# A change to a kernel

A Trainium2 kernel in raw Bass. Each change is traced through the code before it is run; then its result is given, and at the end why.

## The inputs

From the reference program:

~~~python
kernel_name = 'mk_gnn_ffn_d4_gnn_r64_41c606'
~~~

The reference program's inputs, by name, type and shape:

~~~text
x: float32 [128, 512]
src: int32 [2048]
dst: int32 [2048]
edge_weight: float32 [2048]
L0_gnn_emb_1: float32 [512, 128]
L0_gnn_emb_2: float32 [512, 128]
L0_gnn_alpha_p: float32 [1]
L0_gnn_beta_p: float32 [1]
L0_ffn_Wg: float32 [512, 8]
L0_ffn_W1: float32 [8, 512, 1024]
L0_ffn_b1: float32 [8, 1024]
L0_ffn_W2: float32 [8, 1024, 512]
L0_ffn_b2: float32 [8, 512]
L1_gnn_eps: float32 []
L1_gnn_W1: float32 [512, 512]
L1_gnn_b1: float32 [512]
L1_gnn_W2: float32 [512, 512]
L1_gnn_b2: float32 [512]
L1_gnn_gamma: float32 [512]
L1_gnn_beta: float32 [512]
L1_ffn_Wr: float32 [512, 8]
L1_ffn_br: float32 [8]
L1_ffn_W1: float32 [8, 512, 32]
L1_ffn_b1: float32 [8, 32]
L1_ffn_W2: float32 [8, 32, 512]
L1_ffn_b2: float32 [8, 512]
L2_gnn_gate_W: float32 [512, 4]
L2_gnn_gate_b: float32 [4]
L2_gnn_Wl: float32 [4, 2, 512, 512]
L2_gnn_bl: float32 [4, 2, 512]
L2_gnn_Wr: float32 [4, 2, 512, 512]
L2_ffn_rw: float32 [7, 512]
L2_ffn_rb: float32 [7]
L2_ffn_w1: float32 [8, 512, 2048]
L2_ffn_b1: float32 [8, 2048]
L2_ffn_w2: float32 [8, 2048, 512]
L2_ffn_b2: float32 [8, 512]
L3_gnn_Wq: float32 [512, 512]
L3_gnn_Wk: float32 [512, 512]
L3_gnn_Wv: float32 [512, 512]
L3_gnn_Wo: float32 [512, 512]
L3_gnn_ln1_g: float32 [512]
L3_gnn_ln1_b: float32 [512]
L3_gnn_ln2_g: float32 [512]
L3_gnn_ln2_b: float32 [512]
L3_gnn_W1: float32 [512, 32]
L3_gnn_b1: float32 [32]
L3_gnn_W2: float32 [32, 512]
L3_gnn_b2: float32 [512]
L3_ffn_gate_w: float32 [8, 512]
L3_ffn_w1: float32 [8, 1024, 512]
L3_ffn_w2: float32 [8, 512, 1024]
L3_ffn_sg_gate: float32 [1024, 512]
L3_ffn_sg_up: float32 [1024, 512]
L3_ffn_sg_down: float32 [512, 1024]
~~~

## The kernel

This version passes the check below. Parts that the changes do not touch are left out, as marked.

~~~python
from contextlib import ExitStack
import concourse.bass as bass
from concourse import mybir
P = 128
D = 512
KC = D // P
NE = 2048
EC = NE // P
RAW_SLOTS = 8
SPLIT_SLOTS = 4
WIDE_SLOTS = 4
BRIDGE = {"l0g": 0, "l0f": 11, "l1g": 9, "l1f": 35, "l2g": 20, "l2f": 23, "l3g": 11, "l3f": 3}
# ... lines 13 to 20 left out
DK = D // HEADS
# ... lines 22 to 56 left out
COL_HALVES = [slice(0, D // 2), slice(D // 2, D)]
# ... lines 58 to 81 left out
def gnn_ffn_kernel(nc, A, out):
    with ExitStack() as ctx:
        def sb(name, shape, dt=F32):
            return ctx.enter_context(nc.sbuf_tensor(name, shape, dt))
# ... lines 86 to 88 left out
        def sm(name):
            if name not in named:
                named[name] = ctx.enter_context(nc.semaphore("s_" + name))
            return named[name]
# ... lines 93 to 96 left out
        XN = sb("XN", [P, D])
        XT = sb("XT", [P, KC, P])
# ... lines 99 to 108 left out
        affine = sb("affine", [P, 4, D])
        side = sb("side", [P, KC, 256])
        b2 = sb("b2", [33, D])
        brow = sb("brow", [65, D])
        ones = sb("ones", [65, P])
        sel_all = sb("sel_all", [P, E8, P], F32R)
        iota_t = sb("iota_t", [P, P])
        ident = sb("ident", [P, P])
# ... lines 117 to 122 left out
        mat_a = sb("mat_a", [P, P])
# ... lines 124 to 126 left out
        ends = sb("ends", [P, 2, EC])
        st_halves = sb("st_halves", [P, 15])
        wg0 = sb("wg0", [P, KC, E8])
        wr1 = sb("wr1", [P, KC, E8])
        wg2 = sb("wg2", [P, KC, E4])
# ... lines 132 to 138 stand in the diff
        gates = sb("gates", [P, 16])
        gT = sb("gT", [E8, P])
        row = sb("row", [P, 8, E8])
        st = sb("st", [P, 9])
        mv = sb("mv", [P, 2])
        rstd = sb("rstd", [P, 2])
# ... lines 145 to 152 left out
        weight_hot = affine[:].rearrange("p c n -> p (c n)").rearrange("p (k n) -> p k n", n=P)
        diag = agg1
        mat_1 = c_ds
        mat_3 = mat_a
# ... lines 157 to 162 left out
        pre = [bank("pre0"), bank("pre1")]
        tp = bank("tp")
        y = [bank("y0"), bank("y1")]
        wt = [bank("wt0"), bank("wt1")]
        ms = bank("ms")
# ... lines 168 to 182 left out
        def wait_rounded(engine, g, quarters=4, it=None):
            engine.wait_ge(w_hi_ready, at(4 * g + quarters, 32, it))
        def wait_split(engine, g, quarters=4, it=None):
# ... lines 186 to 191 left out
        def wide_loads(queue, name):
            for s in range(WIDE_SLOTS):
                e, part = divmod(s, 2 if name[:2] == "L0" else 4)
                queue.dma_start(bias_wide[:, s], A[name][e, part * D:(part + 1) * D].partition_broadcast(P)).then_inc(
# ... lines 196 to 198 left out
        def _(sp):
            sp.dma_start(ends_i[:].rearrange("p n k -> p (n k)"), A["edges"]).then_inc(sm("edges_in"), 16)
            sp.dma_start(side[:], A["L0_gnn_emb"]).then_inc(sm("emb_in"), 16)
            sp.dma_start(scal[:], A["scalars"].partition_broadcast(P)).then_inc(sm("scal_in"), 16)
            def small(dst, src, sem):
                sp.dma_start(dst, src).then_inc(sm(sem), 16)
            def early_loads(g):
                if g == 3:
                    wide_loads(sp, "L0_ffn_b1")
                    for e in range(WIDE_SLOTS // 2, E8):
                        small(l0_bias_row(e), A["L0_ffn_b1"][e:e + 1, :], "l0_bias_in")
                    for top in (0, E8):
                        small(l2g_raw[top:top + E8, :], A["L2_gnn_bl"].rearrange("e l n -> (e l) n"), "bl_in")
                    small(wg0[:], A["L0_ffn_Wg"], "wg0_in")
                if g == 5:
                    small(b2[0:E8, :], A["L0_ffn_b2"], "b2_l0")
# ... lines 215 to 217 left out
                if g == RAW_SLOTS:
                    small(wr1[:], A["L1_ffn_Wr"], "routers_in")
                    small(wg2[:], A["L2_gnn_gate_W"], "routers_in")
                    small(rwT[:, 0, :, 0:7], A["L2_ffn_rw"], "routers_in")
                    small(rwT[:, 1], A["L3_ffn_gate_w"], "routers_in")
                    small(rbias[:, 0, :], A["L1_ffn_br"].partition_broadcast(P), "rbias_in")
                    small(rbias[:, 1, 0:E4], A["L2_gnn_gate_b"].partition_broadcast(P), "rbias_in")
                    small(rbias[:, 2, 0:7], A["L2_ffn_rb"].partition_broadcast(P), "rbias_in")
                    for i, name in enumerate(("L1_gnn_b1", "L1_gnn_b2")):
                        small(brow[32 * i:32 * i + 1, :], A[name].rearrange("(a n) -> a n", a=1), "brow_in")
                    small(brow[64:65, 0:E8 * H1], A["L1_ffn_b1"].rearrange("(a e) n -> a (e n)", a=1), "brow_in")
# ... lines 229 to 236 stand in the diff
            def load(g, it=None):
                if it is None and g <= RAW_SLOTS + 2:
                    early_loads(g)
                if g >= RAW_SLOTS or it is not None:
                    wait_split(sp, g - RAW_SLOTS, 4, it)
                sp.dma_start(raw[:, g % RAW_SLOTS].rearrange("p c n -> p (c n)"),
                             A["chunks"][at(g, RAW_SLOTS, it)]).then_inc(landed[g % RAW_SLOTS], 16)
# ... lines 244 to 249 left out
            for g in range((2 + turns) * RAW_SLOTS, CHUNKS):
                if g == G_L3G:
                    sp.wait_ge(widened, L2F.widened + L2F.n - WIDE_SLOTS)
                    for i, name in enumerate(("L3_gnn_ln1_g", "L3_gnn_ln1_b", "L3_gnn_ln2_g", "L3_gnn_ln2_b")):
                        small(affine[:, i], A[name].partition_broadcast(P), "affine_l3")
                    sp.wait_ge(sm("seed"), nth("seed", "l2f"))
                    small(b2[0:32, :], A["L3_gnn_W2"], "l3_small_in")
# ... lines 257 to 259 left out
            sp.dma_start(out[:, COL_HALVES[0]], X[:, COL_HALVES[0]]).then_inc(sm("out_written"), 16)
            sp.wait_ge(y_summed, L3F.summed + L3F.n // 2)
            sp.dma_start(out[:, COL_HALVES[1]], X[:, COL_HALVES[1]]).then_inc(sm("out_written"), 16)
            sp.wait_ge(sm("out_written"), 32)
        @block.gpsimd
        def _(pool):
            n = [0]
            def link(ins):
                n[0] += 1
                ins.then_inc(sm("pool_link"), 1)
                pool.wait_ge(sm("pool_link"), n[0])
            link(pool.memset(ident[:], 0.0))
            link(pool.affine_select(out=ident[:], in_=ident[:], compare_op=ALU.not_equal, fill=1.0, base=0,
# ... lines 273 to 277 left out
            def inv_std(tag):
                pool.wait_ge(sm("var"), nth("var", tag))
                pool.tensor_tensor(rstd[:, 1:2], mv[:, 1:2], mhalf[:], ALU.pow).then_inc(sm("rstd"), 1)
            inv_std("l0g")
            pool.wait_ge(sm("src_ready"), EC)
            link(pool.memset(tri[:], 1.0))
# ... lines 284 to 290 stand in the diff
            pool.affine_select(out=half[:, 1:2], in_=half[:, 1:2], compare_op=ALU.is_gt, fill=-1.0, base=8,
                               pattern=[[0, 1]], channel_multiplier=-1).then_inc(sm("half"), 1)
            def widen(pipe, s):
                e, part = divmod(s, pipe.U if pipe.U == 4 else 2)
                bias_row = l0_bias_row(e) if pipe is L0F else l2_bias_row(e)
# ... lines 296 to 301 left out
            for tag in NORMED[1:]:
                inv_std(tag)
                pipe = {"l0f": L0F, "l2f": L2F}.get(tag)
                if pipe is not None:
# ... lines 306 to 309 left out
                    pool.wait_ge(sm("rstd"), nth("rstd", tag))
# ... lines 311 to 315 left out
        def _(act):
            def small(dst, src, sem):
                act.dma_start(dst, src).then_inc(sm(sem), 16)
            small(X[:], A["x"], "x_in")
            def round_chunk(g, it=None):
# ... lines 321 to 325 left out
                act.activation(w_hi[:, g % SPLIT_SLOTS], raw[:, g % RAW_SLOTS], ACT.Copy).then_inc(w_hi_ready, 4)
            def round_half(g, first):
# ... lines 328 to 331 left out
                act.activation(w_hi[:, g % SPLIT_SLOTS, part], raw[:, g % RAW_SLOTS, part], ACT.Copy).then_inc(
# ... lines 333 to 336 left out
            def plain_x(tag, ready):
                for part in range(2):
                    act.wait_ge(sm(ready), half_of(ready, tag, part))
                    copy_turned(part, XT).then_inc(sm("xt32"), 1)
# ... lines 341 to 346 left out
            def round_turned(ready, bank_ap, dst, done):
                act.wait_ge(sm(ready), 1)
                act.activation(dst, bank_ap[:].rearrange("p (c n) -> p c n", n=P), ACT.Copy).then_inc(sm(done), 1)
# ... lines 350 to 353 left out
            def pipeline(pipe, after0):
# ... lines 355 to 374 left out
                def activate(s, it=None):
                    act.wait_ge(chunk_done, at(pipe.chunk(s) + 1, 8, it))
                    if pipe.lead == 0:
                        act.activation(h[:, s % 2], pre[s % 2][:], pipe.act).then_inc(h_ready, 1)
                    else:
                        if s == 0:
                            act.wait_ge(sm("rstd"), nth("rstd", pipe.tag))
                        act.activation(h[:, s % 2], pre[s % 2][:], pipe.act, scale=rstd[:, 1:2]).then_inc(
                            sm("gate_ready") if s < pipe.lead else h_ready, 1)
                def high_turned(s, it=None):
                    act.wait_ge(h_turned, at(pipe.turned + s, 4, it))
                    act.activation(hT_hi[:, (s - 1) % 2], tp[:].rearrange("p (c n) -> p c n", n=P),
                                   ACT.Copy).then_inc(hT_hi_ready, 1)
# ... lines 388 to 399 left out
            def seed_bias(pipe, s, it=None):
# ... lines 401 to 406 left out
                act.activation(pre[s % 2][:], bias_wide[:, s % WIDE_SLOTS], ACT.Copy).then_inc(bias_seeded, 1)
            def weigh_hots(ks):
                for k in ks:
                    act.wait_ge(sm("dst_ready"), k + 1)
                    act.activation(weight_hot[:, k], dst_hot[:, k], ACT.Copy, scale=edge_weight[:, k:k + 1]).then_inc(
# ... lines 412 to 418 left out
            for i, scale in enumerate((-1.0, 1.0)):
                act.wait_ge(sm("l0g_x12"), i + 1)
                act.activation(h[:, 0, i * P:(i + 1) * P], pre[i][:, 0:P], ACT.Copy, scale=scale).then_inc(
# ... lines 422 to 429 left out
            act.activation(w_hi[:, 0, 0:2], raw[:, 0, 0:2], ACT.Copy).then_inc(w_hi_ready, 2)
            act.wait_ge(sm("l0g_vT"), 1)
            act.activation(h[:, 1, 0:P], ms[:, 0:P], ACT.Copy).then_inc(sm("l0g_vTs"), 1)
            act.activation(w_hi[:, 0, 2:4], raw[:, 0, 2:4], ACT.Copy).then_inc(w_hi_ready, 2)
# ... lines 434 to 439 left out
            act.activation(c_sd[:], y[1][:, 0:P], ACT.Copy).then_inc(sm("c_sd"), 1)
# ... lines 441 to 449 left out
            act.activation(bias_hl[0:16, :], l2g_raw, ACT.Copy).then_inc(sm("bias_hi"), 1)
            act.activation(l2g_raw, l2g_raw, ACT.Copy, scale=half[:, 0:1]).then_inc(sm("bias_hi"), 1)
            for e in range(WIDE_SLOTS // 4, 4):
                small(l2_bias_row(e), A["L2_ffn_b1"][e:e + 1, :], "l2_bias_in")
            small(b2[0:E8, :], A["L1_ffn_b2"], "b2_l1")
            round_x("l1g", False)
            for part, cols in enumerate(COL_HALVES):
# ... lines 457 to 460 left out
                act.activation(h[:, 0, cols], (y[1], pre[0])[part][:, 0:D // 2], ACT.Relu).then_inc(sm("l1g_h"), 1)
# ... lines 462 to 464 left out
            round_chunk(G_L1G + 3)
            plain_x("l1f", "xt")
            act.wait_ge(sm("l1f_hT"), 1)
            act.activation(h[:, 1, 0:2 * P], tp[:, 0:2 * P], ACT.Copy).then_inc(sm("l1f_hTs"), 1)
            act.activation(iota_t[:], c_ds[:], ACT.Relu, scale=-1.0, bias=1.0).then_inc(sm("unlinked"), 1)
# ... lines 470 to 475 stand in the diff
            small_done = sm("l1f_done")
            act.wait_ge(small_done, 2)
            for e in range(4, E8):
                small(l2_bias_row(e), A["L2_ffn_b1"][e:e + 1, :], "l2_bias_in")
            small(b2[0:E8, :], A["L2_ffn_b2"], "b2_l2")
            round_x("l2g", True)
            round_turned("l2g_xagg", y[0], aggT_hi[:, 0], "l2g_xagghi")
            def round_agg(s):
                act.wait_ge(sm("l2g_agg"), s)
                act.activation(aggT_hi[:, agg_slot(s - 1)], wt[0][:].rearrange("p (c n) -> p c n", n=P),
                               ACT.Copy).then_inc(sm("l2g_agg_hi"), 1)
            g = G_L2G
            for s in range(E4 + 2):
                if s < E4:
# ... lines 490 to 492 left out
                    act.activation(h[:, s % 2], pre[s % 2][:], ACT.Relu).then_inc(sm("l2g_h"), 1)
# ... lines 494 to 496 left out
                if 1 <= s <= E4:
                    act.wait_ge(sm("l2g_turned"), s)
                    act.activation(hT_hi[:, (s - 1) % 2], tp[:].rearrange("p (c n) -> p c n", n=P), ACT.Copy).then_inc(
# ... lines 500 to 502 left out
                if s >= 2:
# ... lines 504 to 508 left out
                    if s == E4 + 1:
                        for part, cols in enumerate(COL_HALVES):
# ... lines 511 to 514 left out
                            act.activation(weighted[:, s % 2 * D + cols.start:s % 2 * D + cols.stop],
                                           (y[s % 2], ms)[part][:, 0:D // 2], ACT.Relu, scale=gates[:, s - 2:s - 1]).then_inc(
# ... lines 517 to 540 left out
            act.activation(h[:, 0], pre[0][:], ACT.Copy, scale=row[:, 7, 5:6]).then_inc(sm("l3g_q"), 1)
            act.wait_ge(chunk_done, G_L3G + 2)
            for cols in COL_HALVES:
                act.activation(h[:, 1, cols], pre[1][:, cols], ACT.Copy, scale=rstd[:, 1:2]).then_inc(sm("l3g_k"), 1)
            act.wait_ge(sm("l3g_qT"), 1)
            act.activation(scratch[:, 2 * D:3 * D], tp[:], ACT.Copy).then_inc(sm("l3g_qTs"), 1)
# ... lines 547 to 554 left out
            act.activation(values[:, :, 0:DK], y[0][:].rearrange("p (h d) -> p h d", d=DK), ACT.Copy,
                           scale=rstd[:, 1:2]).then_inc(
                sm("l3g_v"), 1)
            exp_half(1)
            round_half(G_L3F, 2)
            round_halves("l3g_aT", hT_hi[:, 0], "l3g_aThi")
            round_half(G_L3F + 1, 0)
            round_half(G_L3F + 1, 2)
            round_half(G_L3F + 2, 0)
# ... lines 564 to 570 stand in the diff
            pipeline(L3F, lambda: exp_logits("l3f", E8))
        @block.tensor
        def _(pe):
            def product(g, dst, xs_hi, xs_lo, start, stop, it=None, seeded=False, low=None, high=None, between=None):
                hi, lo = w_hi[:, g % SPLIT_SLOTS], w_lo[:, g % SPLIT_SLOTS]
# ... lines 576 to 578 left out
                for i, (xs, ws, k) in enumerate(passes):
# ... lines 580 to 587 left out
                    last = pe.matmul(dst, xs[:, k], ws[:, k], start=start and i == 0,
                                     stop=stop and i == len(passes) - 1, skip_group_check=seeded)
                last.then_inc(chunk_done, 1)
            def product_halves(g, dsts, xs_hi, xs_lo, start, stop, low, first_done=None, high=None, between=None):
# ... lines 592 to 595 left out
                for part, cols in enumerate(COL_HALVES):
                    for i, (xs, ws, k) in enumerate(passes):
# ... lines 598 to 605 left out
                        last = pe.matmul(dsts[part][:, 0:D // 2], xs[:, k], ws[:, k, cols], start=start and i == 0,
                                         stop=stop and i == len(passes) - 1)
                    if part == 0 and first_done is not None:
                        last.then_inc(first_done, 1)
                last.then_inc(chunk_done, 1)
            def turn(dst, src, done, n=KC):
                for c in range(n):
                    last = pe.transpose(dst[:, c * P:(c + 1) * P], src[:, c * P:(c + 1) * P], ident[:])
                last.then_inc(done, 1)
            def turn_half(src, part, done):
                for c in range(2):
                    col = (2 * part + c) * P
                    last = pe.transpose(turned[part][:, c * P:(c + 1) * P], src[:, col:col + P], ident[:])
                last.then_inc(done, 1)
            def keep_clock(n):
                for _ in range(n):
                    pe.transpose(wt[1][:, 0:P], ident[:], ident[:])
# ... lines 623 to 627 left out
            def logits(tag, w, E):
                for c in range(KC):
                    if c % 2 == 0:
                        pe.wait_ge(sm("xt32"), half_of("xt32", tag, c // 2))
                    last = pe.matmul(ms[:, 0:E], XT[:, c], w[:, c, 0:E], start=c == 0, stop=c == KC - 1)
                last.then_inc(sm("logits"), 1)
            def turn_gates(tag, n):
                pe.wait_ge(sm("gates"), nth("gates", tag))
                pe.transpose(ms[0:n, 0:P], gates[:, 0:n], ident[:]).then_inc(sm("gT"), 1)
# ... lines 637 to 639 left out
            def pipeline(pipe, router, seeded, between=None):
                def step(s, it=None):
# ... lines 642 to 682 left out
                    if s == 3 and seeded:
                        seed(pipe.tag, wt[0][:]).then_inc(sm("seed"), 1)
# ... lines 685 to 710 left out
            for i in range(2):
                for c in range(KC):
                    last = pe.matmul(pre[i][:, 0:P], side[:, c, i * P:(i + 1) * P], XT[:, c],
                                     start=c == 0, stop=c == KC - 1)
                last.then_inc(sm("l0g_x12"), 1)
            weighted_edges(range(3, HOTS_AHEAD))
            pe.wait_ge(sm("l0g_x12s"), 2)
            pe.matmul(ms[:, 0:P], h[:, 0, 0:P], h[:, 0, P:2 * P], start=True, stop=True).then_inc(sm("l0g_sim"), 1)
# ... lines 719 to 726 left out
            pe.transpose(ms[:, 0:P], mat_b[:], ident[:]).then_inc(sm("l0g_vT"), 1)
# ... lines 728 to 730 left out
            pe.matmul(tp[:, 0:P], mat_a[:], v_T, start=True, stop=True).then_inc(sm("l0g_zT"), 1)
            pe.wait_ge(sm("l0g_diag"), 1)
            pe.matmul(wt[1][:, 0:P], v_T, diag[:], start=True, stop=False)
# ... lines 734 to 736 left out
            pe.matmul(wt[1][:, 0:P], agg2[:], mat_1[:], start=False, stop=True).then_inc(sm("l0g_m3"), 1)
# ... lines 738 to 742 left out
            for bank_ap, cols in zip((wt[0], tp), COL_HALVES):
# ... lines 744 to 746 left out
            def graph_matrices(s):
                if s == L0F.n:
                    pe.wait_ge(sm("c_sd"), 1)
                    pe.transpose(ms[:, 0:P], c_sd[:], ident[:]).then_inc(sm("c_dsT"), 1)
            turn_x("l0f")
# ... lines 752 to 758 stand in the diff
            pe.wait_ge(sm("x_left"), 1)
            pe.matmul(y[1][:, 0:D // 2], ones[0:1, :], brow[0:1, COL_HALVES[0]], start=True, stop=False)
            pe.wait_ge(y_summed, L0F.summed + L0F.n // 2)
            pe.matmul(pre[0][:, 0:D // 2], ones[0:1, :], brow[0:1, COL_HALVES[1]], start=True, stop=False)
            pe.wait_ge(sm("agg1"), 1)
            keep_clock(BRIDGE["l1g"])
            for part in range(2):
                pe.wait_ge(sm("xn"), half_of("xn", "l1g", part))
                for c in range(2):
                    col = (2 * part + c) * P
                    last = pe.matmul(turned[part][:, c * P:(c + 1) * P], XN[:, col:col + P], agg1[:], start=True,
                                     stop=True)
                last.then_inc(sm("xt"), 1)
# ... lines 772 to 774 left out
            product_halves(G_L1G, (y[1], pre[0]), x_hi, x_lo, False, True, (sm("xlo"), half_of("xlo", "l1g", 1)),
                           sm("l1g_up_left"), (sm("xhi"), half_of("xhi", "l1g", 0)), lambda: turn_l1g(0))
            def down(part, rows):
# ... lines 778 to 788 left out
                for k in ks:
                    last = pe.matmul(dst, hT_lo[:, 0, k], w_hi[:, i, k, cols], start=False, stop=k == KC - 1)
# ... lines 791 to 801 left out
            for c in range(KC):
                last = pe.matmul(pre[0][:, 0:256], XT[:, c], side[:, c], start=False, stop=c == KC - 1)
            last.then_inc(sm("l1f_pre"), 1)
            pe.wait_ge(sm("agg2_rows"), 1)
            pe.transpose(wt[0][:, 0:P], mat_a[:], ident[:]).then_inc(sm("agg2T"), 1)
# ... lines 807 to 811 left out
            for bank_ap, cols in zip(y, COL_HALVES):
                pe.matmul(bank_ap[:, 0:D // 2], gT[:], b2[0:E8, cols], start=True, stop=False)
            pe.wait_ge(sm("l1f_hTs"), 1)
            pe.wait_ge(sm("l1f_w2"), 16)
            for bank_ap, cols in zip(y, COL_HALVES):
                for c in range(2):
# ... lines 818 to 823 stand in the diff
                last = pe.matmul(y[0][:, c * P:(c + 1) * P], XN[:, c * P:(c + 1) * P], agg2[:], start=True, stop=True)
            last.then_inc(sm("l2g_xagg"), 1)
            g = G_L2G
            pe.wait_ge(sm("bl_split"), 1)
            pe.wait_ge(sm("sel_all"), 1)
            for s in range(E4 + 2):
                if s < E4:
                    pe.matmul(pre[s % 2][:], sel_all[:, 2 * s], bias_hl[:], start=True, stop=False)
                    product(g, pre[s % 2][:], x_hi, x_lo, False, False, low=(sm("xlo"), half_of("xlo", "l2g", 1)),
# ... lines 833 to 835 left out
                    product(g + 1, pre[s % 2][:], aggT_hi[:, 0], aggT_lo[:, 0], False, True, low=(sm("l2g_xagglo"), 1))
# ... lines 837 to 839 left out
                if 1 <= s <= E4:
# ... lines 841 to 846 left out
                    for c in range(KC):
                        last = pe.matmul(wt[0][:, c * P:(c + 1) * P], hs[:, c * P:(c + 1) * P], agg2[:], start=True,
                                         stop=True)
                    last.then_inc(sm("l2g_agg"), 1)
# ... lines 851 to 885 left out
            for part in range(2):
                pe.wait_ge(sm("l3g_k"), part + 1)
                for c in range(2):
                    col = (2 * part + c) * P
                    last = pe.transpose(k_turned[part][:, c * P:(c + 1) * P], h[:, 1, col:col + P], ident[:])
                last.then_inc(sm("l3g_kT"), 1)
            def scores():
                pe.wait_ge(sm("l3g_qTs"), 1)
                for j in range(HEADS // 2):
                    if j % 2 == 0:
                        pe.wait_ge(sm("l3g_kTs"), j // 2 + 1)
                    for p in range(2):
                        rows = slice(p * DK, (p + 1) * DK)
                        last = pe.matmul(scored[p][:, j * P:(j + 1) * P],
                                         scratch[rows, 2 * D + j * P:2 * D + (j + 1) * P],
                                         scratch[rows, 3 * D + j * P:3 * D + (j + 1) * P], start=False, stop=True,
                                         skip_group_check=True)
                last.then_inc(sm("l3g_scores"), 1)
            product(G_L3G + 2, y[0][:], x_hi, x_lo, True, True, between=scores)
            def turn_exps(p):
                pe.wait_ge(sm("l3g_exp"), p + 1)
                for j in range(HEADS // 2):
                    i = 4 * p + j
                    last = pe.transpose((tp, y[1])[p][:, j * P:(j + 1) * P], scratch[:, i * P:(i + 1) * P], ident[:])
                last.then_inc(sm("l3g_pT"), 1)
            probs_T = side[:].rearrange("p c n -> p (c n)")
            def weigh_values(p):
                pe.wait_ge(sm("l3g_pTs"), p + 1)
                for j in range(HEADS // 2):
                    i, hd = 4 * p + j, 2 * j + p
                    last = pe.matmul(pre[p][:, j * (DK + 1):(j + 1) * (DK + 1)], probs_T[:, i * P:(i + 1) * P],
                                     values[:, hd], start=True, stop=True)
                last.then_inc(sm("l3g_av"), 1)
            turn_exps(0)
            keep_clock(6)
# ... lines 921 to 923 left out
            weigh_values(0)
            weigh_values(1)
            keep_clock(6)
            for part in range(2):
                pe.wait_ge(sm("l3g_a"), part + 2)
# ... lines 929 to 944 stand in the diff
            keep_clock(BRIDGE_L3G_OUT[0])
            pe.wait_ge(sm("var"), nth("var", "l3g_out"))
            keep_clock(BRIDGE_L3G_OUT[1])
            pe.wait_ge(sm("var"), nth("var", "l3f"))
            turn_x("l3f")
            pipeline(L3F, lambda: logits("l3f", rwT[:, 1], E8), False)
        @block.vector
        def _(dve):
            n = [0]
            def link(ins):
                n[0] += 1
                ins.then_inc(dve_link, 1)
                dve.wait_ge(dve_link, n[0])
            def chunks4(ap):
                return ap[:].rearrange("p (c n) -> p c n", n=P)
            def statistics(tag, src):
                link(dve.bn_stats(st[:, 0:6], src))
                dve.bn_aggr(mv[:], st[:]).then_inc(sm("var"), 1)
            def var_of_halves(tag):
                dve.bn_aggr(mv[:], st_halves[:]).then_inc(sm("var"), 1)
# ... lines 965 to 970 left out
            def centre_scale(tag, dst, src, gamma):
                dve.wait_ge(sm("var"), nth("var", tag))
                return dve.scalar_tensor_tensor(out=dst, in0=src, scalar=mv[:, 0:1], in1=gamma, op0=ALU.subtract,
                                                op1=ALU.mult)
            def times_rstd_plus(dst, src, add):
                return dve.scalar_tensor_tensor(out=dst, in0=src, scalar=rstd[:, 1:2], in1=add, op0=ALU.mult,
                                                op1=ALU.add)
            def normalise_x(tag):
                dve.wait_ge(sm("rstd"), nth("rstd", tag))
                for cols in COL_HALVES:
                    dve.tensor_scalar(XN[:, cols], X[:, cols], mv[:, 0:1], rstd[:, 1:2], ALU.subtract,
                                      ALU.mult).then_inc(sm("xn"), 1)
            def centre_x(tag):
                dve.wait_ge(sm("var"), nth("var", tag))
                for cols in COL_HALVES:
                    dve.tensor_scalar(XN[:, cols], X[:, cols], mv[:, 0:1], None, ALU.subtract).then_inc(sm("xn"), 1)
# ... lines 987 to 1039 left out
            def negative_max(tag, E):
                link(dve.reduce_max(row[:, 7, 2:3], row[:, 0, 0:E], AX_X))
                dve.tensor_scalar(row[:, 7, 0:1], row[:, 7, 2:3], -1.0, None, ALU.mult).then_inc(sm("max"), 1)
# ... lines 1043 to 1047 left out
            def copy_gates(tag):
                dve.wait_ge(sm("gT"), nth("gT", tag))
                dve.tensor_copy(gT[:], ms[0:E8, 0:P]).then_inc(sm("gTs"), 1)
            def pipeline(pipe, router, per_gate, seeded, between=None, early=None, following=None):
                def step(s, it=None):
# ... lines 1053 to 1065 left out
                    if s < pipe.lead:
                        dve.wait_ge(sm("gate_ready"), s + 1)
                        dve.wait_ge(chunk_done, pipe.chunk(s) + 2)
                        dve.scalar_tensor_tensor(out=h[:, s % 2], in0=y[s % 2][:], scalar=rstd[:, 1:2], in1=h[:, s % 2],
                                                 op0=ALU.mult, op1=ALU.mult).then_inc(sm("shared_ready"), 1)
# ... lines 1071 to 1078 left out
                    if s == 3 and seeded:
                        dve.wait_ge(sm("seed"), nth("seed", pipe.tag))
                        dve.tensor_tensor(X[:], X[:], wt[0][:], ALU.add).then_inc(y_summed, 1)
                    if between is not None and it is None:
                        between(s)
                def add_pair(q, it=None):
                    last = pipe.chunk(2 * q + 3) + (1 if 2 * q + 3 < pipe.n else 0)
                    dve.wait_ge(chunk_done, at(last + 1, 8, it))
# ... lines 1087 to 1089 left out
                    dve.scalar_tensor_tensor(out=X[:], in0=y[q % 2][:], scalar=gate, in1=X[:], op0=ALU.mult,
                                             op1=ALU.add).then_inc(y_summed, 1)
                def last_pair(q):
                    gate = gates[:, q // per_gate:q // per_gate + 1]
                    dve.wait_ge(y_summed, pipe.summed + q)
                    for part, cols in enumerate(COL_HALVES):
# ... lines 1096 to 1099 left out
                        dve.scalar_tensor_tensor(out=X[:, cols], in0=(y[q % 2], pre[0])[part][:, 0:D // 2], scalar=gate,
                                                 in1=X[:, cols], op0=ALU.mult, op1=ALU.add).then_inc(
# ... lines 1102 to 1137 left out
            dve.tensor_reduce(row[:, 0, 0:1], mat_a[:], AX_X, ALU.min).then_inc(sm("min"), 1)
# ... lines 1139 to 1148 left out
            dve.scalar_tensor_tensor(out=mat_b[:], in0=ident[:], scalar=total, in1=mat_a[:],
                                     op0=ALU.mult, op1=ALU.add).then_inc(sm("l0g_v"), 1)
# ... lines 1151 to 1156 left out
            dve.tensor_scalar(mat_a[:], mat_b[:], k_row, None, ALU.mult).then_inc(sm("l0g_a"), 1)
            dve.tensor_scalar(diag[:], ident[:], b_row, None, ALU.mult).then_inc(sm("l0g_diag"), 1)
            dve.wait_ge(sm("l0g_diag"), 1)
            dve.tensor_tensor(mat_1[:], mat_a[:], diag[:], ALU.add).then_inc(sm("l0g_m1"), 1)
# ... lines 1161 to 1167 left out
            dve.scalar_tensor_tensor(out=mat_3[:], in0=wt[1][:, 0:P], scalar=k_row, in1=diag[:], op0=ALU.mult,
                                     op1=ALU.add).then_inc(sm("l0g_m3s"), 1)
# ... lines 1170 to 1182 left out
            def graph_matrices(s):
                if s == L0F.n + 1:
                    split_part(G_L1G, 0, 1)
                if s == L0F.n:
# ... lines 1187 to 1189 left out
                    dve.scalar_tensor_tensor(out=agg1[:], in0=ident[:], scalar=row[:, 3, 3:4], in1=ms[:, 0:P],
                                             op0=ALU.mult, op1=ALU.add).then_inc(sm("agg1"), 1)
# ... lines 1192 to 1218 left out
            dve.wait_ge(sm("rstd"), nth("rstd", "l1g_out"))
# ... lines 1220 to 1223 left out
            dve.tensor_scalar(mat_a[:], c_ds[:], row[:, 3, 2:3], None, ALU.mult).then_inc(sm("agg2_rows"), 1)
            normalise_x("l1f")
            dve.tensor_tensor(sel_cols[:], ident[:, 0:E8], ident[:, E8:2 * E8], ALU.add).then_inc(sm("sel_cols"), 1)
# ... lines 1227 to 1232 left out
            dve.scalar_tensor_tensor(out=h[:, 0, 0:256].rearrange("p (e n) -> p e n", n=H1),
                                     in0=pre[0][:, 0:256].rearrange("p (e n) -> p e n", n=H1), scalar=0.0,
                                     in1=gates[:, 0:E8].unsqueeze(2).broadcast_to([P, E8, H1]), op0=ALU.max,
                                     op1=ALU.mult).then_inc(sm("l1f_h"), 1)
# ... lines 1237 to 1239 left out
            dve.scalar_tensor_tensor(out=hl, in0=hl.bitcast(F32), scalar=half[:, 1:2], in1=l2g_raw, op0=ALU.mult,
                                     op1=ALU.add).then_inc(sm("bl_split"), 1)
            split_part(G_L1G + 2, 2, 2)
            dve.wait_ge(sm("agg2T"), 1)
            dve.tensor_copy(agg2[:], wt[0][:, 0:P]).then_inc(sm("agg2"), 1)
            for part, cols in enumerate(COL_HALVES):
                dve.wait_ge(sm("l1f_y"), part + 1)
                dve.tensor_tensor(X[:, cols], X[:, cols], y[part][:, 0:D // 2], ALU.add).then_inc(sm("l1f_done"), 1)
# ... lines 1248 to 1253 stand in the diff
            split_part(G_L1G + 3, 1, 3)
            low_turned("l2g_xagghi", y[0], aggT_hi[:, 0], aggT_lo[:, 0], "l2g_xagglo")
            def low_agg(s):
                dve.wait_ge(sm("l2g_agg_hi"), s)
                dve.tensor_tensor(aggT_lo[:, agg_slot(s - 1)], chunks4(wt[0]), aggT_hi[:, agg_slot(s - 1)].bitcast(F32),
                                  ALU.subtract).then_inc(sm("l2g_agg_lo"), 1)
            g = G_L2G
            for s in range(E4 + 2):
# ... lines 1262 to 1275 left out
                if s >= 2:
# ... lines 1277 to 1289 left out
                    dve.tensor_tensor(X[:], X[:], weighted[:, (s % 2) * D:(s % 2 + 1) * D], ALU.add).then_inc(
# ... lines 1291 to 1301 left out
            def route_tree():
# ... lines 1303 to 1307 left out
                for width, (a, b) in ((2, (3, 4)), (4, (4, None))):
# ... lines 1309 to 1312 left out
                    last = dve.tensor_tensor(nxt[:, :, 1], leaf, p[:, width - 1:2 * width - 1], ALU.mult)
                    if b is None:
                        last.then_inc(sm("gates"), 1)
# ... lines 1316 to 1323 left out
            dve.wait_ge(sm("rstd"), nth("rstd", "l3g"))
            dve.tensor_scalar(row[:, 7, 5:6], rstd[:, 1:2], DK ** -0.5, None, ALU.mult).then_inc(sm("q_scale"), 1)
# ... lines 1326 to 1342 left out
            for p in range(2):
                dve.wait_ge(sm("l3g_pT"), p + 1)
                dve.tensor_tensor(side[:, 2 * p:2 * p + 2].rearrange("p c n -> p (c n)").rearrange(
                    "p (c n) -> p c n", n=P), chunks4((tp, y[1])[p]), c_sd[:].unsqueeze(1).broadcast_to([P, 4, P]),
                    ALU.mult).then_inc(sm("l3g_pTs"), 1)
                if p == 0:
                    split_part(G_L3G + 3, 3, 1)
            for p in range(2):
                hs = slice(4 * p, 4 * p + 4)
                dve.wait_ge(sm("l3g_av"), p + 1)
                sums = pre[p][:, 0:4 * (DK + 1)].rearrange("t (j d) -> t j d", d=DK + 1)
                link(dve.tensor_scalar(row[:, 2, hs].unsqueeze(2), sums[:, :, DK:DK + 1], 1e-30, None, ALU.max))
                link(dve.reciprocal(row[:, 3, hs], row[:, 2, hs]))
                weighed = h[:, 0].rearrange("t (j p d) -> t p j d", p=2, d=DK)[:, p]
                for js in [slice(0, 4)] if p == 0 else [slice(0, 2), slice(2, 4)]:
                    dve.tensor_tensor(weighed[:, js], sums[:, js, 0:DK], row[:, 3, hs][:, js].unsqueeze(2).broadcast_to(
                        [P, js.stop - js.start, DK]), ALU.mult).then_inc(sm("l3g_a"), 1)
# ... lines 1360 to 1362 left out
            for part, cols in enumerate(COL_HALVES):
                if part == 0:
                    dve.wait_ge(sm("l3g_left"), 1)
                else:
                    dve.wait_ge(chunk_done, G_L3G + 4)
                link(dve.scalar_tensor_tensor(out=ms[:, cols], in0=XN[:, cols], scalar=rstd[:, 1:2],
                                              in1=(pre[1], y[1])[part][:, 0:D // 2], op0=ALU.mult, op1=ALU.add))
# ... lines 1370 to 1386 stand in the diff
            dve.wait_ge(sm("rstd"), nth("rstd", "l3g_out"))
            link(times_rstd_plus(X[:], h[:, 1], X[:]))
            statistics("l3f", X[:])
            centre_x("l3f")
            split_part(G_L3F + 1, 1, 1)
# ... lines 1392 to 1395 left out
            def route_l3():
                dve.wait_ge(sm("rstd"), nth("rstd", "l3f"))
                dve.wait_ge(sm("logits"), nth("logits", "l3f"))
                link(dve.tensor_scalar(row[:, 0, 0:E8], ms[:, 0:E8], rstd[:, 1:2], None, ALU.mult))
# ... lines 1400 to 1405 left out
                link(dve.tensor_scalar(gates[:, 1:1 + E8], row[:, 2, 0:E8], row[:, 7, 4:5], None, ALU.mult))
# ... lines 1407 to 1422 left out
def _laid_out(inputs):
# ... lines 1424 to 1435 left out
    order += _in_order([gate[0], up[0], gate[1], up[1]] + [m for e in w["L3_ffn_w1"] for m in _squares(e.T)],
                       [m for e in [w["L3_ffn_sg_down"]] + list(w["L3_ffn_w2"]) for m in _squares(e.T)], L3F.lead)
    chunks = np.stack(order).reshape(CHUNKS, KC, P, D).transpose(0, 2, 1, 3).reshape(CHUNKS, P, KC * D)
    def by_rows(m):
        return m.reshape(KC, P, m.shape[1]).transpose(1, 0, 2)
# ... lines 1441 to 1446 stand in the diff
    arrays["L1_ffn_W1"] = by_rows(w["L1_ffn_W1"].transpose(1, 0, 2).reshape(D, E8 * H1))
    arrays["L1_ffn_W2"] = w["L1_ffn_W2"].reshape(2, P, D).transpose(1, 0, 2)
    arrays["chunks"] = chunks
    arrays["edges"] = np.concatenate([w[name].reshape(P, EC).view(np.int32) for name in ("src", "dst", "edge_weight")],
                                     axis=1)
    arrays["scalars"] = np.concatenate([w[name].reshape(1) for name in (
        "L0_gnn_alpha_p", "L0_gnn_beta_p", "L1_gnn_eps")])
    return {name: np.ascontiguousarray(a) for name, a in arrays.items()}
def kernel(**inputs):
# ... lines 1456 to 1458 left out
    arrays, handles = {}, {}
    for name, a in _laid_out(inputs).items():
        arrays["in_" + name] = a
        handles[name] = nc.dram_tensor("in_" + name, a.shape, mybir.dt.from_np(a.dtype), kind="ExternalInput").ap()
    out = nc.dram_tensor("out_x", (P, D), F32, kind="ExternalOutput").ap()
    gnn_ffn_kernel(nc, handles, out)
    result = run_bass_kernel_spmd(nc, [arrays], core_ids=[0])
    return result.results[0]["out_x"]
~~~

## The check

Each version is built for the chip and then run in the instruction-level simulator with its race detector on. The run must end, and the outputs must be finite and agree with the reference within bounds. A version can fail by a data race, a semaphore race, a deadlock, NaN or inf, wrong values, a read of memory that it has not written, or a refusal by the build. The simulator fills memory that was never written with NaN and refuses most reads of bytes that still belong to an earlier tile.

## Change 1, to the kernel above

~~~diff
--- before.py
+++ after.py
@@ -132,7 +132,8 @@
         rwT = sb("rwT", [P, 2, KC, E8])
         rbias = sb("rbias", [P, 3, E8])
         l3w1 = sb("l3w1", [P, KC, 32])
-        l3b1 = sb("l3b1", [32, 1])
+        beta_col = sb("beta_col", [P, KC])
+        shift = sb("shift", [P, 33])
         fT = sb("fT", [33, P])
         scal = sb("scal", [P, 3])
         ab = sb("ab", [P, 2])
@@ -229,8 +230,9 @@
                     small(affine[:, 0], A["L1_gnn_gamma"].partition_broadcast(P), "affine_l1")
                     small(affine[:, 1], A["L1_gnn_beta"].partition_broadcast(P), "affine_l1")
                     small(affine[:, 2:4], A["L1_ffn_W2"], "l1f_w2")
-                    small(l3w1[:], A["L3_gnn_W1"], "l3_small_in")
-                    small(l3b1[:], A["L3_gnn_b1"].rearrange("(n a) -> n a", a=1), "l3_small_in")
+                    small(l3w1[:], A["L3_gnn_W1"], "brow_in")
+                    small(beta_col[:], A["L3_gnn_ln1_b_cols"], "brow_in")
+                    small(brow[64:65, 256:288], A["L3_gnn_b1"].rearrange("(a n) -> a n", a=1), "brow_in")
                 if g == RAW_SLOTS + 2:
                     sp.wait_ge(sm("l0g_x12"), 1)
                     small(side[:], A["L1_ffn_W1"], "l1f_w1")
@@ -284,7 +286,7 @@
             link(pool.affine_select(out=tri[:], in_=tri[:], compare_op=ALU.is_gt, fill=0.0, base=0,
                                     pattern=[[1, E8], [-1, E8]], channel_multiplier=0))
             link(pool.memset(ones[:], 1.0))
-            link(pool.memset(fT[:], 1.0))
+            link(pool.memset(shift[:, 32:33], 1.0))
             link(pool.memset(half[:], 1.0))
             link(pool.affine_select(out=half[:, 0:1], in_=half[:, 0:1], compare_op=ALU.is_gt, fill=0.0, base=-7,
                                     pattern=[[0, 1]], channel_multiplier=1))
@@ -470,6 +472,9 @@
             act.wait_ge(sm("sel_cols"), 1)
             act.activation(sel_all[:], sel_cols[:].unsqueeze(2).broadcast_to([P, E8, P]), ACT.Copy).then_inc(
                 sm("sel_all"), 1)
+            act.wait_ge(sm("brow_in"), 96)
+            act.activation(side[:, :, 0:P], beta_col[:].unsqueeze(2).broadcast_to([P, KC, P]), ACT.Copy).then_inc(
+                sm("sel_all"), 1)
             act.wait_ge(sm("unlinked"), 1)
             act.activation(pen[:], iota_t[:], ACT.Copy, scale=MASKED)
             act.activation(ident_r[:], ident[:], ACT.Copy).then_inc(sm("ident_r"), 1)
@@ -564,7 +569,7 @@
             round_half(G_L3F + 2, 2)
             round_halves("l3g_midT", XT, "l3g_midTs")
             act.wait_ge(sm("l3g_f1"), 1)
-            act.activation(fT[0:32, :], ms[0:32, 0:P], ACT.Relu, bias=l3b1[:, 0:1]).then_inc(sm("l3g_f1s"), 1)
+            act.activation(fT[:], ms[0:33, 0:P], ACT.Relu).then_inc(sm("l3g_f1s"), 1)
             round_half(G_L3F + 3, 0)
             round_half(G_L3F + 3, 2)
             round_x("l3f", True)
@@ -752,7 +757,7 @@
             pe.wait_ge(sm("wg0_in"), 16)
             pe.wait_ge(sm("b2_l0"), 16)
             pipeline(L0F, lambda: logits("l0f", wg0, E8), True, graph_matrices)
-            pe.wait_ge(sm("brow_in"), 48)
+            pe.wait_ge(sm("brow_in"), 96)
             pe.wait_ge(y_summed, L0F.summed + L0F.n // 2 - 1)
             for bank_ap, cols in zip((pre[1], y[0]), COL_HALVES):
                 pe.matmul(bank_ap[:, 0:D // 2], ones[32:33, :], brow[32:33, cols], start=True, stop=False)
@@ -818,6 +823,11 @@
                     last = pe.matmul(bank_ap[:, 0:D // 2], h[:, 1, c * P:(c + 1) * P], affine[:, 2 + c, cols], start=False,
                                      stop=c == 1)
                 last.then_inc(sm("l1f_y"), 1)
+            pe.wait_ge(sm("sel_all"), 2)
+            for c in range(KC):
+                pe.matmul(wt[1][:, P:P + 32], side[:, c, 0:P], l3w1[:, c], start=c == 0, stop=False)
+            pe.matmul(wt[1][:, P:P + 32], ones[64:65, :], brow[64:65, 256:288], start=False, stop=True).then_inc(
+                sm("agg2T"), 1)
             turn_x("l2g")
             pe.wait_ge(sm("agg2"), 1)
             for c in range(KC):
@@ -929,16 +939,19 @@
                 turn_half(h[:, 0], part, sm("l3g_aT"))
             product_halves(G_L3G + 3, (pre[1], y[1]), hT_hi[:, 0], hT_lo[:, 0], True, True, (sm("l3g_aTlo"), 2),
                            sm("l3g_left"), (sm("l3g_aThi"), 1))
-            keep_clock(22)
+            keep_clock(16)
             for part in range(2):
                 pe.wait_ge(sm("l3g_mid"), part + 1)
                 turn_half(h[:, 1], part, sm("l3g_midT"))
-            pe.wait_ge(sm("l3_small_in"), 64)
+            pe.wait_ge(sm("l3g_mid"), 3)
+            pe.matmul(ms[0:33, 0:P], shift[:], mat_a[:], start=True, stop=False, skip_group_check=True)
             for c in range(KC):
                 if c % 2 == 0:
                     pe.wait_ge(sm("l3g_midTs"), c // 2 + 1)
-                last = pe.matmul(ms[0:32, 0:P], l3w1[:, c], XT[:, c], start=c == 0, stop=c == KC - 1)
+                last = pe.matmul(ms[0:32, 0:P], l3w1[:, c], XT[:, c], start=False, stop=c == KC - 1,
+                                 skip_group_check=True)
             last.then_inc(sm("l3g_f1"), 1)
+            pe.wait_ge(sm("l3_small_in"), 32)
             pe.wait_ge(sm("l3g_f1s"), 1)
             for bank_ap, cols in zip((y[0], pre[0]), COL_HALVES):
                 pe.matmul(bank_ap[:, 0:D // 2], fT[:], b2[:, cols], start=True, stop=True).then_inc(sm("l3g_f2"), 1)
@@ -1248,6 +1261,8 @@
                 dve.wait_ge(sm("l1f_done"), part + 1)
                 half_statistics(part, X[:, cols])
             var_of_halves("l2g")
+            dve.wait_ge(sm("agg2T"), 2)
+            dve.tensor_copy(shift[:, 0:32], wt[1][:, P:P + 32])
             normalise_x("l2g")
             split_part(G_L1G + 3, 0, 1)
             low_x("l2g")
@@ -1370,17 +1385,20 @@
                 half_statistics(part, ms[:, cols])
             var_of_halves("l3g_mid")
             dve.wait_ge(sm("affine_l3"), 64)
-            link(centre_scale("l3g_mid", h[:, 1], ms[:], affine[:, 0]))
+            for cols in COL_HALVES:
+                centre_scale("l3g_mid", h[:, 1, cols], ms[:, cols], affine[:, 0, cols]).then_inc(sm("l3g_mid"), 1)
             dve.wait_ge(sm("rstd"), nth("rstd", "l3g_mid"))
-            for cols in COL_HALVES:
-                times_rstd_plus(h[:, 1, cols], h[:, 1, cols], affine[:, 1, cols]).then_inc(sm("l3g_mid"), 1)
+            link(dve.tensor_tensor(row[:, 7, 4:5], mv[:, 1:2], rstd[:, 1:2], ALU.mult))
+            dve.tensor_scalar(mat_a[:], ident[:], row[:, 7, 4:5], None, ALU.mult).then_inc(sm("l3g_mid"), 1)
+            dve.wait_ge(sm("l3g_mid"), 2)
+            link(times_rstd_plus(h[:, 0], h[:, 1], affine[:, 1]))
             link(dve.tensor_tensor(X[:], X[:], affine[:, 3], ALU.add))
             split_part(G_L3F, 2, 2)
             split_part(G_L3F + 1, 0, 1)
-            dve.wait_ge(sm("l3g_mid"), 2)
             for part, cols in enumerate(COL_HALVES):
                 dve.wait_ge(sm("l3g_f2"), part + 1)
-                link(dve.tensor_tensor(ms[:, cols], h[:, 1, cols], (y[0], pre[0])[part][:, 0:D // 2], ALU.add))
+                link(dve.scalar_tensor_tensor(out=ms[:, cols], in0=(y[0], pre[0])[part][:, 0:D // 2],
+                                              scalar=rstd[:, 1:2], in1=h[:, 0, cols], op0=ALU.mult, op1=ALU.add))
                 half_statistics(part, ms[:, cols])
             var_of_halves("l3g_out")
             link(centre_scale("l3g_out", h[:, 1], ms[:], affine[:, 2]))
@@ -1441,6 +1459,7 @@
     arrays = {name: w[name] for name in _AS_THEY_ARE}
     for name in ("L0_ffn_Wg", "L1_ffn_Wr", "L2_gnn_gate_W", "L3_gnn_W1"):
         arrays[name] = by_rows(w[name])
+    arrays["L3_gnn_ln1_b_cols"] = by_rows(w["L3_gnn_ln1_b"].reshape(D, 1)).reshape(P, KC)
     for name in ("L2_ffn_rw", "L3_ffn_gate_w"):
         arrays[name] = by_rows(w[name].T)
     arrays["L0_gnn_emb"] = by_rows(np.concatenate([w["L0_gnn_emb_1"], w["L0_gnn_emb_2"]], axis=1))
~~~

### Trace

1. The diff in order.
- SBUF: `l3b1` goes; `beta_col [P,4]` and `shift [P,33]` arrive.
- SP: `l3w1`, `beta_col` and `brow[64:65, 256:288]` load on `brow_in`; two `l3_small_in` loads go.
- Pool: the memset moves from `fT` to `shift[:, 32:33]`.
- ACT: waits for `brow_in` 96, then writes `side[:, :, 0:P]` and increments `sel_all` again.
- ACT: `fT[:]` is written from `ms[0:33, 0:P]`, with no bias.
- PE: the `brow_in` wait goes from 48 to 96.
- PE: waits for `sel_all` 2, runs five matmuls into `wt[1][:, 128:160]` and increments `agg2T` again.
- PE: `keep_clock` 22 becomes 16; a `shift` x `mat_a` matmul seeds `ms[0:33]`; `l3_small_in` is awaited at 32.
- DVE: waits for `agg2T` 2, then copies `wt[1][:, 128:160]` to `shift`.
- DVE: `l3g_mid` now gets three increments, `mat_a` is rewritten, and `h[:, 0]` takes the normalised residual.
- Host: `L3_gnn_ln1_b_cols` is added.

2. Algebra. Before: relu(W1ᵀ(rstd·u+beta)+b1), then W2 and b2. With std = `mv[:,1:2]`·`rstd`, every row of `shift` holds beta·W1+b1. Since `mat_a` is `ident` scaled per partition by std, the seed gives row j, column n = shift_j·std_n. Row 32 is 1·std_n. Relu commutes with the positive rstd. The final `scalar_tensor_tensor` multiplies by `rstd[:, 1:2]`, so b2 returns with weight std·rstd = 1. The residual `h[:,0]` is u·rstd+beta. The values agree.

3. DMA counts. `brow_in` had 2 + 1 loads = 48; three more make 96. Both waits ask for the whole total. `brow[64:65, 0:E8*H1]` ends at 256, consistent with `pre[0][:, 0:256]`, and 256:288 fits within 512. `l3_small_in` fell from 64 to 32. A printed load is `b2[0:32]`; its partner lies in lines 257 to 259, left out, and the old 64 minus two removed loads fits. `l3w1` is first read after PE's wait for `brow_in` 96. Closed.

4. Does ACT overwrite `side` while PE reads `L1_ffn_W1`? PE reads it in `pe.matmul(pre[0][:, 0:256], XT[:, c], side[:, c]...)`, incrementing `l1f_pre`. DVE builds `h[:,0,0:256]` from `pre[0]`, and PE turns that for `l1f_hT`. ACT passes `act.wait_ge(sm("l1f_hT"), 1)` before the new write. Closed. The next printed write that names `side` is DVE's at `l3g_pTs`, far behind the new PE reads.

5. Can the extra waits deadlock? ACT reaches `sel_all` 2 needing `l1f_hT`, `sel_cols` and the DMAs, all before PE's stop after `l1f_y`. DVE's wait for `agg2T` 2 needs PE only as far as those five matmuls; PE needs no later DVE work for them. The later `pe.wait_ge(sm("sel_all"), 1)` is already satisfied. Each doubled semaphore is incremented by a single in-order engine. No cycle.

6. The PSUM group in `wt[1]`. `start=c == 0` clears the bank's bits, columns 128:160 accumulate over four chunks plus the `ones[64:65]` row, and nothing else runs on PE between them. The operands start at the same partition, 64. The result is sound when `agg2T` reaches 2.

7. What does PE do to bank `wt1` after that increment? `keep_clock` is `pe.transpose(wt[1][:, 0:P], ident[:], ident[:])`, n times, with no wait. The next statement after the new group is `turn_x("l2g")`. Its body is in lines 623 to 627, left out. `BRIDGE` carries `"l2g": 20`, and the only spelled-out use is `keep_clock(BRIDGE["l1g"])`, at the one place where `turn_x` is not called because `agg1` replaces the identity. That a bridge of 20 transposes is issued at the head of `turn_x("l2g")` is thus an inference, though a strong one.

8. Does anything hold those transposes until DVE has read? DVE's `dve.tensor_copy(shift[:, 0:32], wt[1][:, P:P + 32])` increments nothing by itself. The first following DVE increment in print is `xn`, from `normalise_x("l2g")`. A bridge is meant to fill the time before `xn`, so it would run before that wait. On the DVE side, the copy follows two adds, `half_statistics` and `var_of_halves`, exactly the stretch that the bridge covers. The bytes differ (columns 0:128 against 128:160), but all partitions and the bank are common. The Trainium skill's PSUM page states that TensorE writes and VectorE reads of one bank × quadrant at once raise `PSUM_COLLISION`, disjoint columns included, and that the guard must be by bank.

9. Is the same sharing ordered elsewhere? The `l1g` bridge stands behind `pe.wait_ge(sm("agg1"), 1)`. Halves that DVE reads while PE goes on live in different banks, such as `(y[1], pre[0])`. The new copy has no such separation from dummy transposes in `wt[1]`.

10. The layer 3 seed. DVE writes `ms`, then reads both halves in `centre_scale`, which give `l3g_mid` 1 and 2. PE touches `ms[0:33]` only after `pe.wait_ge(sm("l3g_mid"), 3)`, so both reads are complete. `mat_a` is complete at 3. The start clears quadrants 0 and 1; the four following matmuls with `start=False` add on rows 0:32. Row 32 is finished by the seed alone, and both kinds carry `skip_group_check=True`. ACT reads after `l3g_f1`, on the last in-order matmul. Closed.

11. DVE hazards in layer 3. `link` around the `row[:, 7, 4:5]` product precedes its use as a scalar. `dve.wait_ge(sm("l3g_mid"), 2)` precedes reading `h[:,1]`; the preceding `link` also completed behind those two writes. Overwriting `h[:,0]` follows `dve.wait_ge(chunk_done, G_L3G + 4)`, by which PE's `turn_half(h[:, 0], ...)` is finished. `h[:,0]` is linked before its read at `l3g_f2`. The final operation takes one PSUM tensor (`y[0]` or `pre[0]`) and one SBUF tensor, which is legal. `ms` is rewritten after `l3g_f2`, itself after ACT's `l3g_f1s`.

12. Initialisation and space. `shift` column 32 comes from Pool and columns 0:32 from the DVE copy, before PE's read at `l3g_mid` 3. `fT` is now written in all 33 rows by ACT. SBUF grows by under 200 bytes per partition before padding; the total cannot be formed. `by_rows(...(D,1)).reshape(P, KC)` matches `beta_col`.

13. Weighing. Arithmetic, counts, `ms` and `side` close. The one open place is bank `wt1` around `turn_x("l2g")`: a DVE read without an order against PE's bridge transposes in the same bank. It rests on an unprinted body, so it is likely rather than proved, and it would be met in layer 2, before every layer 3 change. The forecast is a PSUM bank conflict there; if the bridge is placed otherwise, the version should pass.

Verdict before the run: it fails with a data race (chance of passing: 39 in 100).

### Result

The version failed with a data race.

~~~text
PsumBankConflict: PSUM bank conflict (core 0): DVE READ(wt1) and the earlier PE WRITE(wt1) both use PSUM bank 6, partitions 0-31, and nothing orders them: the earlier instruction is PE instruction #717 and engine DVE is only synchronized with PE instructions through #698.
Prior Instruction I-2050 :  PE Matmult out=[dt.float32@wt1_set:[[512, 128], [1, 128]]] in=[dt.float32@ident_set:[[128, 128], [1, 128]], dt.float32@ident_set:[[128, 128], [1, 128]]] start_tensor_calc=True stop_tensor_calc=True is_transpose=True tile_size=(128, 128) tile_position=(0, 0) 
Current Instruction I-3863 : DVE TensorCopy wait:S[s_agg2T]>=2 out=[dt.float32@shift_set:[[33, 128], [1, 32]]] in=[dt.float32@wt1_set+128:[[512, 128], [1, 32]]] 
~~~

## Trying a fix

Steps 7 and 8 found it: PE #717 is an identity transpose into `wt1` columns 0:128, unordered with DVE's `shift` copy, which knows PE only through #698. The repair can hold PE before `turn_x("l2g")` until that copy completes; a second `agg2` increment can carry this.

~~~diff
--- before.py
+++ after.py
@@ -829,4 +829,5 @@
             pe.matmul(wt[1][:, P:P + 32], ones[64:65, :], brow[64:65, 256:288], start=False, stop=True).then_inc(
                 sm("agg2T"), 1)
+            pe.wait_ge(sm("agg2"), 2)
             turn_x("l2g")
             pe.wait_ge(sm("agg2"), 1)
@@ -1263,5 +1264,5 @@
             var_of_halves("l2g")
             dve.wait_ge(sm("agg2T"), 2)
-            dve.tensor_copy(shift[:, 0:32], wt[1][:, P:P + 32])
+            dve.tensor_copy(shift[:, 0:32], wt[1][:, P:P + 32]).then_inc(sm("agg2"), 1)
             normalise_x("l2g")
             split_part(G_L1G + 3, 0, 1)
~~~

PE's next write to `wt1` now follows the copy. DVE reaches the copy on `l1f_y` and `agg2T` 2, both raised before PE's new wait, so no cycle is visible. Both `agg2` increments come from DVE in order, and the later wait for 1 still holds. An unprinted wait on `agg2` could matter only if it reset or counted differently. The remaining risk is a layer 3 fault that the run never reached. Chance of passing: 85 in 100.

The patched version passed the check.

The pass confirms that the order on bank `wt1` was what was missing up to the copy, and that the layer 3 changes run in the simulator; the patched version was not run on a chip. The patch cures the fault. It gives up the overlap of the bridge with DVE's adds and statistics. Another place, which was not tried, is `wt[0]`, with PE waiting for `agg2` before the new group, provided the left-out `turn_x` body allows it.

## Why change 1 failed

The deciding rule is on the Trainium skill's PSUM page: two engines must be ordered per bank × quadrant, not per address.

Before the change, no printed DVE line read `wt[1]` in the stretch before `turn_x("l2g")`, so the dummy transposes there had no printed DVE reader to meet.

A chip would be harmed if the accesses overlap in time: the page reports `PSUM_COLLISION` and wrong data for colliding readers.

The trace in hindsight. Steps 7 and 8 decided it. Both rested on the left-out body of `turn_x`, as step 7 said; the message shows the `ident` by `ident` transpose into `wt1`, and the pass with the wait put before `turn_x("l2g")` agrees with its being issued there, though the body itself is not printed. Step 3 leaned on left-out lines for the second `l3_small_in` load. Recounted: 6 × 16 = 96 for `brow_in`, 2 × 16 = 32 for `l3_small_in`, five matmuls in the new group, and SBUF growth of 16 + 132 − 4 = 144 bytes per partition, under the 200 stated. The trace named no second fault, and the patched version keeps the layer 3 seed, which the simulator accepted.

To carry over. When a change parks a PSUM result in spare columns of a bank, list every access to the same bank and 32-partition quadrants that may run beside the producer or the reader, reads and clock-keeping dummy transposes included, and order those of different engines; disjoint columns do not separate two engines.
